# Pacing of the later embedding gathers on the Pool queue, and the order of the Vector engine's work for the first two batch tiles

A Trainium2 kernel in raw Bass, reviewed for correctness before it was run.

## The reference

~~~python
import numpy as np
import jax
import jax.numpy as jnp
def _softmax(x, axis=-1):
    return jax.nn.softmax(x, axis=axis)
def _gelu(x):
    return jax.nn.gelu(x, approximate=True)
def _silu(x):
    return jax.nn.silu(x)
def _sigmoid(x):
    return jax.nn.sigmoid(x)
def _layernorm(x, axis=-1, eps=1e-05):
    m = jnp.mean(x, axis=axis, keepdims=True)
    v = jnp.var(x, axis=axis, keepdims=True)
    return (x - m) / jnp.sqrt(v + eps)
def _scatter_add(tgt, idx, src, axis=0):
    return tgt.at[idx].add(src)
def _segment_sum(src, seg, n):
    return jax.ops.segment_sum(src, seg, n)
kernel_name = 'mk_dlrm_tower_d1_rec_r8_6b107f'
def setup_inputs(seed: int=0):
    np.random.seed(seed)
    _w = jnp.asarray
    def _rec_inputs():
        import jax
        import jax.numpy as jnp
        _tk = jax.random.key(seed)
        ids = jnp.stack([jax.random.randint(jax.random.fold_in(_tk, 200 + f), (512,), 0, v, jnp.int32) for f, v in enumerate([125000, 12500, 1000, 12500, 1000, 1250, 1000, 12500, 1250, 1250, 12500, 1250, 1250, 1000, 1000, 1250, 1250, 1000, 1000, 12500, 1250, 12500, 12500, 1000, 1000, 1250])], axis=1)
        tbl_0 = 0.05 * jax.random.normal(jax.random.fold_in(_tk, 500 + 0), (125000, 128), jnp.float32)
        tbl_1 = 0.05 * jax.random.normal(jax.random.fold_in(_tk, 500 + 1), (12500, 128), jnp.float32)
        tbl_2 = 0.05 * jax.random.normal(jax.random.fold_in(_tk, 500 + 2), (1000, 128), jnp.float32)
        tbl_3 = 0.05 * jax.random.normal(jax.random.fold_in(_tk, 500 + 3), (12500, 128), jnp.float32)
        tbl_4 = 0.05 * jax.random.normal(jax.random.fold_in(_tk, 500 + 4), (1000, 128), jnp.float32)
        tbl_5 = 0.05 * jax.random.normal(jax.random.fold_in(_tk, 500 + 5), (1250, 128), jnp.float32)
        tbl_6 = 0.05 * jax.random.normal(jax.random.fold_in(_tk, 500 + 6), (1000, 128), jnp.float32)
        tbl_7 = 0.05 * jax.random.normal(jax.random.fold_in(_tk, 500 + 7), (12500, 128), jnp.float32)
        tbl_8 = 0.05 * jax.random.normal(jax.random.fold_in(_tk, 500 + 8), (1250, 128), jnp.float32)
        tbl_9 = 0.05 * jax.random.normal(jax.random.fold_in(_tk, 500 + 9), (1250, 128), jnp.float32)
        tbl_10 = 0.05 * jax.random.normal(jax.random.fold_in(_tk, 500 + 10), (12500, 128), jnp.float32)
        tbl_11 = 0.05 * jax.random.normal(jax.random.fold_in(_tk, 500 + 11), (1250, 128), jnp.float32)
        tbl_12 = 0.05 * jax.random.normal(jax.random.fold_in(_tk, 500 + 12), (1250, 128), jnp.float32)
        tbl_13 = 0.05 * jax.random.normal(jax.random.fold_in(_tk, 500 + 13), (1000, 128), jnp.float32)
        tbl_14 = 0.05 * jax.random.normal(jax.random.fold_in(_tk, 500 + 14), (1000, 128), jnp.float32)
        tbl_15 = 0.05 * jax.random.normal(jax.random.fold_in(_tk, 500 + 15), (1250, 128), jnp.float32)
        tbl_16 = 0.05 * jax.random.normal(jax.random.fold_in(_tk, 500 + 16), (1250, 128), jnp.float32)
        tbl_17 = 0.05 * jax.random.normal(jax.random.fold_in(_tk, 500 + 17), (1000, 128), jnp.float32)
        tbl_18 = 0.05 * jax.random.normal(jax.random.fold_in(_tk, 500 + 18), (1000, 128), jnp.float32)
        tbl_19 = 0.05 * jax.random.normal(jax.random.fold_in(_tk, 500 + 19), (12500, 128), jnp.float32)
        tbl_20 = 0.05 * jax.random.normal(jax.random.fold_in(_tk, 500 + 20), (1250, 128), jnp.float32)
        tbl_21 = 0.05 * jax.random.normal(jax.random.fold_in(_tk, 500 + 21), (12500, 128), jnp.float32)
        tbl_22 = 0.05 * jax.random.normal(jax.random.fold_in(_tk, 500 + 22), (12500, 128), jnp.float32)
        tbl_23 = 0.05 * jax.random.normal(jax.random.fold_in(_tk, 500 + 23), (1000, 128), jnp.float32)
        tbl_24 = 0.05 * jax.random.normal(jax.random.fold_in(_tk, 500 + 24), (1000, 128), jnp.float32)
        tbl_25 = 0.05 * jax.random.normal(jax.random.fold_in(_tk, 500 + 25), (1250, 128), jnp.float32)
        _rk = jax.random.fold_in(_tk, 7)
        r_dense_features = -0.000520686 + 1.00062 * jax.random.normal(jax.random.fold_in(_rk, 101), (512, 128), jnp.float32)
        W_top1 = 0.0405887 * jax.random.normal(jax.random.fold_in(_tk, 801), (607, 512), jnp.float32)
        W_top2 = 0.0441942 * jax.random.normal(jax.random.fold_in(_tk, 802), (512, 256), jnp.float32)
        W_top3 = 0.0625 * jax.random.normal(jax.random.fold_in(_tk, 803), (256, 1), jnp.float32)
        b_top1 = jnp.zeros((512,), jnp.float32)
        b_top2 = jnp.zeros((256,), jnp.float32)
        return (r_dense_features, ids, tbl_0, tbl_1, tbl_2, tbl_3, tbl_4, tbl_5, tbl_6, tbl_7, tbl_8, tbl_9, tbl_10, tbl_11, tbl_12, tbl_13, tbl_14, tbl_15, tbl_16, tbl_17, tbl_18, tbl_19, tbl_20, tbl_21, tbl_22, tbl_23, tbl_24, tbl_25, W_top1, b_top1, W_top2, b_top2, W_top3)
    r_dense_features, ids, tbl_0, tbl_1, tbl_2, tbl_3, tbl_4, tbl_5, tbl_6, tbl_7, tbl_8, tbl_9, tbl_10, tbl_11, tbl_12, tbl_13, tbl_14, tbl_15, tbl_16, tbl_17, tbl_18, tbl_19, tbl_20, tbl_21, tbl_22, tbl_23, tbl_24, tbl_25, W_top1, b_top1, W_top2, b_top2, W_top3 = _rec_inputs()
    def _L0_rec_setup():
        import jax, jax.numpy as jnp
        import numpy as np
        B, F, D = (2048, 26, 128)
        key = jax.random.key(seed)
        k1, k2 = jax.random.split(key)
        dense_features = jax.random.normal(k1, (B, D), dtype=jnp.float32)
        sparse_values = jax.random.normal(k2, (B, F, D), dtype=jnp.float32)
        return {'dense_features': dense_features, 'sparse_values': sparse_values}
    _L0_rec_all = _L0_rec_setup()
    _L0_rec_in = {k: v for k, v in _L0_rec_all.items() if k in ()}
    del _L0_rec_all
    return {'r_dense_features': r_dense_features, 'ids': ids, 'tbl_0': tbl_0, 'tbl_1': tbl_1, 'tbl_2': tbl_2, 'tbl_3': tbl_3, 'tbl_4': tbl_4, 'tbl_5': tbl_5, 'tbl_6': tbl_6, 'tbl_7': tbl_7, 'tbl_8': tbl_8, 'tbl_9': tbl_9, 'tbl_10': tbl_10, 'tbl_11': tbl_11, 'tbl_12': tbl_12, 'tbl_13': tbl_13, 'tbl_14': tbl_14, 'tbl_15': tbl_15, 'tbl_16': tbl_16, 'tbl_17': tbl_17, 'tbl_18': tbl_18, 'tbl_19': tbl_19, 'tbl_20': tbl_20, 'tbl_21': tbl_21, 'tbl_22': tbl_22, 'tbl_23': tbl_23, 'tbl_24': tbl_24, 'tbl_25': tbl_25, 'W_top1': W_top1, 'b_top1': b_top1, 'W_top2': W_top2, 'b_top2': b_top2, 'W_top3': W_top3}
def reference(r_dense_features, ids, tbl_0, tbl_1, tbl_2, tbl_3, tbl_4, tbl_5, tbl_6, tbl_7, tbl_8, tbl_9, tbl_10, tbl_11, tbl_12, tbl_13, tbl_14, tbl_15, tbl_16, tbl_17, tbl_18, tbl_19, tbl_20, tbl_21, tbl_22, tbl_23, tbl_24, tbl_25, W_top1, b_top1, W_top2, b_top2, W_top3):
    import jax
    import jax.numpy as jnp
    def _L0_rec_ref(dense_features, sparse_values):
        import jax, jax.numpy as jnp
        import numpy as np
        B, F, D = (2048, 26, 128)
        sd = jnp.einsum('bfd,bd->bf', sparse_values, dense_features)
        ss = jnp.einsum('bfd,bgd->bfg', sparse_values, sparse_values)
        iu, ju = jnp.triu_indices(F, k=1)
        pairs = ss[:, iu, ju]
        return jnp.concatenate([dense_features, sd, pairs], axis=1)
    e = jnp.stack([tbl_0[ids[:, 0]], tbl_1[ids[:, 1]], tbl_2[ids[:, 2]], tbl_3[ids[:, 3]], tbl_4[ids[:, 4]], tbl_5[ids[:, 5]], tbl_6[ids[:, 6]], tbl_7[ids[:, 7]], tbl_8[ids[:, 8]], tbl_9[ids[:, 9]], tbl_10[ids[:, 10]], tbl_11[ids[:, 11]], tbl_12[ids[:, 12]], tbl_13[ids[:, 13]], tbl_14[ids[:, 14]], tbl_15[ids[:, 15]], tbl_16[ids[:, 16]], tbl_17[ids[:, 17]], tbl_18[ids[:, 18]], tbl_19[ids[:, 19]], tbl_20[ids[:, 20]], tbl_21[ids[:, 21]], tbl_22[ids[:, 22]], tbl_23[ids[:, 23]], tbl_24[ids[:, 24]], tbl_25[ids[:, 25]]], axis=1)
    z = _L0_rec_ref(r_dense_features, e)
    z = z.reshape(z.shape[0], -1)
    h = jnp.concatenate([z, r_dense_features], axis=1)
    h = jnp.maximum(h @ W_top1 + b_top1, 0.0)
    h = jnp.maximum(h @ W_top2 + b_top2, 0.0)
    y = h @ W_top3
    return y
_drawn_inputs = setup_inputs
def setup_inputs(seed=0):
    import zlib
    import numpy as np
    out = dict(_drawn_inputs(seed))
    spreads = {'b_top1': (0.0, 0.1), 'b_top2': (0.0, 0.1)}
    factors = {}
    for name, (base, spread) in spreads.items():
        noise = np.random.default_rng([zlib.crc32(name.encode()), seed]).standard_normal(out[name].shape)
        drawn = base * np.exp(spread * noise) if base else spread * noise
        out[name] = jnp.asarray(drawn.astype(out[name].dtype))
    for name, factor in factors.items():
        out[name] = (out[name] * factor).astype(out[name].dtype)
    return out
~~~

## The kernel before

This version passed the check below.

~~~python
from contextlib import ExitStack
import numpy as np
import concourse.bass as bass
from concourse import mybir
F32 = mybir.dt.float32
F32R = mybir.dt.float32r
I32 = mybir.dt.int32
I16 = mybir.dt.int16
ALU = mybir.AluOpType
ACT = mybir.ActivationFunctionType
P = 128
BATCH, DIM, FIELDS = 512, 128, 26
TILES = BATCH // P
SLOTS = FIELDS + 1
HALF = (SLOTS - 1) // 2
ETS = SLOTS + 1
H1, H2 = 512, 256
ONEHOT = [2, 4, 6, 13, 14, 17, 18, 23, 24, 5, 8, 9]
CHUNKS = [8, 8, 8, 8, 8, 8, 8, 8, 8, 10, 10, 10]
NOH = len(ONEHOT)
CH_MAX = max(CHUNKS)
ROW_COLS = CH_MAX
GATHERED = [f for f in range(FIELDS) if f not in ONEHOT]
GROUP = [4, 4, 3, 3]
GROUPS = len(GROUP)
GROUP_AT = [sum(GROUP[:i]) for i in range(GROUPS + 1)]
DENSE_SLOT = 23
SET_SLOT = [0, 2, 4, 6, 8, 10]
GROUP_SLOT = [12, 16, 20, 24]
assert GROUP_AT[-1] == len(GATHERED) and SLOTS % 2 == 1
RAWS = 3
SETS = [[0, 1], [2, 3], [4, 5], [6, 7], [8, 9], [10, 11]]
SET_COUNT = len(SETS)
def unit_columns(u):
    n = [CHUNKS[j] for j in SETS[u // 2]]
    half, rest = min(n) // 2, (min(n) + max(n)) // 2
    cs = [*range(half), *range(min(n), rest)] if u % 2 == 0 else [*range(half, min(n)), *range(rest, max(n))]
    return [(c, s) for c in cs for s in range(len(n)) if c < n[s]]
UNITS = 2 * SET_COUNT
COLS = [unit_columns(u) for u in range(UNITS)]
COLS_MAX = max(len(q) for q in COLS)
MARKS = [[(c, [x for x, _ in q].index(c), [s for x, s in q if x == c][0], [x for x, _ in q].count(c))
          for c in sorted({x for x, _ in q})] for q in COLS]
TURN_BANKS = 3
PARTS = 8
ACT_MARKS = [0, 1, 1, 1, 1, 0, 1, 1, 1, 1, 1, 1]
ACT_AT = [3, 3, 3, 3, 3, 3, 3, 3, 3, 3, 4, 4]
def by_act(u, m):
    return ACT_AT[u] <= m < ACT_AT[u] + ACT_MARKS[u]
DVE_MARKS = [len(MARKS[u]) - ACT_MARKS[u] for u in range(UNITS)]
NEAR = SLOTS - HALF
ZCH = 3
ZF = SLOTS // ZCH
ZK = ZF * HALF
AHEAD = ZF + HALF
BLK = 32
QUADS = P // BLK
NT1, NT2 = H1 // P, H2 // P
def slot_fields():
    at = {DENSE_SLOT: 0}
    for slot, fields in zip(SET_SLOT, SETS):
        at.update({slot + s: 1 + ONEHOT[j] for s, j in enumerate(fields)})
    at.update({GROUP_SLOT[i] + k: 1 + GATHERED[GROUP_AT[i] + k] for i in range(GROUPS) for k in range(GROUP[i])})
    return [at[slot] for slot in range(SLOTS)]
def w1_pair_rows():
    of = slot_fields()
    rows = []
    for f in range(SLOTS):
        for step in range(1, HALF + 1):
            a, b = sorted((of[f], of[(f + step) % SLOTS]))
            if a == 0:
                rows.append(DIM + b - 1)
            else:
                i, j = a - 1, b - 1
                rows.append(DIM + FIELDS + i * FIELDS - i * (i + 1) // 2 + j - i - 1)
    return rows
def dlrm_tower(nc, ids, ids_oh, dense_t, oh_tables, tables, w1_pairs, w1_dense, w2, w3, b1, b2, ident, rows, out):
    ctx = ExitStack()
    with ctx:
        def sb(name, shape, dt=F32):
            return ctx.enter_context(nc.sbuf_tensor(name, shape, dt))
        def psum(name, shape):
            return ctx.enter_context(nc.psum_tensor(name, shape, F32))
        def sem(name):
            return ctx.enter_context(nc.semaphore(name))
        ids_sb = sb("ids_sb", [P, TILES * FIELDS], I32)
        ids_bc = sb("ids_bc", [P, NOH, BATCH], I16)
        ident_sb = sb("ident_sb", [P, P])
        rows_sb = sb("rows_sb", [P, 2 * ROW_COLS + 1])
        raw = sb("raw", [P, RAWS, COLS_MAX * DIM])
        hi = sb("hi", [P, 2, COLS_MAX * DIM], F32R)
        lo = sb("lo", [P, 2, COLS_MAX * DIM], F32R)
        onehot = sb("onehot", [P, 2, COLS_MAX * BATCH], F32R)
        dist = sb("dist", [P, 2 * BATCH])
        vecs = sb("vecs", [P, BATCH, ETS])
        dense = sb("dense", [P, BATCH])
        got = sb("got", [P, TILES, len(GATHERED), DIM])
        zfull = sb("zfull", [P, SLOTS + HALF, BLK])
        pairs = sb("pairs", [P, SLOTS, HALF])
        zt = sb("zt", [ZK, ZCH, P])
        w1p_sb = sb("w1p_sb", [ZK, ZCH, H1])
        w1d_sb = sb("w1d_sb", [P, 2, H1])
        w2_sb = sb("w2_sb", [P, NT1, H2])
        w3_sb = sb("w3_sb", [P, NT2])
        b1_sb = sb("b1_sb", [P, NT1])
        b2_sb = sb("b2_sb", [P, NT2])
        h1 = sb("h1", [P, 2, NT1, P])
        h2 = dist[:].rearrange("p (m b) -> p m b", m=NT2)
        y_sb = sb("y_sb", [P, TILES])
        turn_ps = [psum(f"turn_ps{i}", [P, 512]) for i in range(TURN_BANKS)]
        gram_banks = psum("gram_ps", [P, 2, 512])
        gram_ps = gram_banks[:].rearrange("p s (b g) -> p (s b) g", g=BLK)
        zt_ps = psum("zt_ps", [P, 512])
        h1_banks = psum("h1_ps", [P, 2, 512])
        h1_ps = [h1_banks[:, i, :] for i in range(2)]
        set_banks = [gram_banks, h1_banks]
        h1_at = [[h1_ps[t % 2][:, n * P:(n + 1) * P] for n in range(NT1)] for t in range(TILES - 1)]
        h2_at = [[h1_ps[t % 2][:, m * P:(m + 1) * P] for m in range(NT2)] for t in range(TILES - 1)]
        h1_at.append([turn_ps[1 + n // 2][:, n % 2 * P:(n % 2 + 1) * P] for n in range(NT1)])
        h2_at.append([turn_ps[1 + m][:, 0:P] for m in range(NT2)])
        y_ps = zt_ps[:, ZCH * P:ZCH * P + TILES]
        zt0_ps = turn_ps[0][0:ZK, 0:P]
        ids_in = sem("ids_in")
        rows_in = sem("rows_in")
        bc_in = [sem(f"bc_in{k}") for k in range(SET_COUNT)]
        table_in = [sem(f"table_in{u}") for u in range(UNITS)]
        table0_in = sem("table0_in")
        ident_in = sem("ident_in")
        dense_in = sem("dense_in")
        weights_in = sem("weights_in")
        dense_moved = sem("dense_moved")
        gathered = [[sem(f"gathered{t}_{i}") for i in range(GROUPS)] for t in range(TILES)]
        hi_ready = sem("hi_ready")
        lo_ready = sem("lo_ready")
        oh_dve = sem("oh_dve")
        dist_ready = sem("dist_ready")
        oh_act = sem("oh_act")
        looked_up = sem("looked_up")
        fixed_ready = sem("fixed_ready")
        turned = sem("turned")
        vecs_moved = sem("vecs_moved")
        gram_done = sem("gram_done")
        z_ready = sem("z_ready")
        near_ready = sem("near_ready")
        pairs_ready = sem("pairs_ready")
        zt_done = sem("zt_done")
        zt_ready = sem("zt_ready")
        zt0_ready = sem("zt0_ready")
        w1_summed = sem("w1_summed")
        h1_done = sem("h1_done")
        h1a_ready = sem("h1a_ready")
        h1b_ready = sem("h1b_ready")
        h2_done = sem("h2_done")
        h2_ready = sem("h2_ready")
        h2_far_ready = sem("h2_far_ready")
        y_done = sem("y_done")
        y_ready = sem("y_ready")
        out_done = sem("out_done")
        def walk(f0, f1):
            z = zfull[:]
            return bass.AP(z.tensor, z.offset + BLK + (BLK + 1) * f0, [z.ap[0], [BLK + 1, f1 - f0], [BLK, HALF]])
        def width(u):
            return len(COLS[u]) * DIM
        def dve_marks(u, m):
            return sum(DVE_MARKS[:u]) + sum(not by_act(u, i) for i in range(m))
        def act_marks(u, m):
            return sum(ACT_MARKS[:u]) + sum(by_act(u, i) for i in range(m))
        def mark_of(u, q):
            return [c for c, _, _, _ in MARKS[u]].index(COLS[u][q][0])
        def columns(u, m):
            c, q, s, n = MARKS[u][m]
            j = SETS[u // 2][s]
            there = onehot[:, u % 2, q * BATCH:(q + n) * BATCH].rearrange("p (n b) -> p n b", n=n)
            return there, ids_bc[:, j:j + n, :]
        block = ctx.enter_context(nc.Block())
        @block.sync
        def _(sp):
            half = width(0) // 2
            sp.dma_start(ids_sb[:], ids).then_inc(ids_in, 16)
            sp.dma_start(ids_bc[:, 0:len(SETS[0]), :], ids_oh[0:len(SETS[0])].rearrange("(o j) b -> o j b", o=1).to_broadcast(
                [P, len(SETS[0]), BATCH])).then_inc(bc_in[0], 16)
            sp.dma_start(raw[:, 0, 0:half], oh_tables[0][:, 0:half]).then_inc(table0_in, 16)
            sp.dma_start(raw[:, 0, half:width(0)], oh_tables[0][:, half:]).then_inc(table_in[0], 16)
            for u in range(1, UNITS):
                if u >= RAWS:
                    sp.wait_ge(lo_ready, u - RAWS + 1)
                sp.dma_start(raw[:, u % RAWS, 0:width(u)], oh_tables[u]).then_inc(table_in[u], 16)
                if u == 1:
                    sp.dma_start(ident_sb[:], ident).then_inc(ident_in, 16)
                if u % 2 == 1 and u < UNITS - 1:
                    k = u // 2 + 1
                    j, n = SETS[k][0], len(SETS[k])
                    sp.dma_start(ids_bc[:, j:j + n, :], ids_oh[j:j + n].rearrange("(o j) b -> o j b", o=1).to_broadcast(
                        [P, n, BATCH])).then_inc(bc_in[k], 16)
            sp.dma_start(dense[:], dense_t).then_inc(dense_in, 16)
            for there, here in ((w1p_sb, w1_pairs), (w1d_sb, w1_dense), (w2_sb, w2), (w3_sb, w3), (b1_sb, b1), (b2_sb, b2)):
                sp.dma_start(there[:], here).then_inc(weights_in, 16)
            sp.wait_ge(y_ready, 1)
            sp.dma_start(out, y_sb[:]).then_inc(out_done, 16)
            sp.wait_ge(out_done, 16)
        @block.gpsimd
        def _(pool):
            pool.wait_ge(ids_in, 16)
            for t in range(TILES):
                for i, k in ((i, k) for i in range(GROUPS) for k in range(GROUP_AT[i], GROUP_AT[i + 1])):
                    at = t * FIELDS + GATHERED[k]
                    nc.gpsimd.indirect_dma_start(
                        out=got[:, t, k, :], out_offset=None, in_=tables[k],
                        in_offset=bass.IndirectOffsetOnAxis(ap=ids_sb[:, at:at + 1], axis=0),
                    ).then_inc(gathered[t][i], 16)
        @block.scalar
        def _(act):
            half = width(0) // 2
            act.dma_start(rows_sb[:], rows).then_inc(rows_in, 16)
            def split(u):
                if u >= 2:
                    act.wait_ge(looked_up, u - 1)
                if u == 0:
                    act.wait_ge(table0_in, 16)
                    nc.scalar.activation(hi[:, 0, 0:half], raw[:, 0, 0:half], ACT.Copy).then_inc(hi_ready, 1)
                    act.wait_ge(table_in[0], 16)
                    nc.scalar.activation(hi[:, 0, half:width(0)], raw[:, 0, half:width(0)], ACT.Copy).then_inc(hi_ready, 1)
                else:
                    act.wait_ge(table_in[u], 16)
                    nc.scalar.activation(hi[:, u % 2, 0:width(u)], raw[:, u % RAWS, 0:width(u)], ACT.Copy).then_inc(hi_ready, 1)
            def mark(u):
                act.wait_ge(rows_in, 16)
                act.wait_ge(bc_in[u // 2], 16)
                for m in range(ACT_AT[u], ACT_AT[u] + ACT_MARKS[u]):
                    c, _, _, fields = MARKS[u][m]
                    there, row_numbers = columns(u, m)
                    far = dist[:, 0:fields * BATCH].rearrange("p (n b) -> p n b", n=fields)
                    n = act_marks(u, m)
                    if n > 0:
                        act.wait_ge(oh_act, n)
                    nc.scalar.activation(far, row_numbers, ACT.Square, bias=rows_sb[:, ROW_COLS + c:ROW_COLS + c + 1]
                                         ).then_inc(dist_ready, 1)
                    act.wait_ge(dist_ready, n + 1)
                    nc.scalar.activation(there, far, ACT.Relu, bias=rows_sb[:, 2 * ROW_COLS:], scale=-1.0
                                         ).then_inc(oh_act, 1)
            def move_looked_up(k, b0=0, b1=BATCH):
                act.wait_ge(looked_up, 2 * k + 2)
                at, n = SET_SLOT[k], len(SETS[k])
                nc.scalar.activation(vecs[:, b0:b1, at:at + n], set_banks[k % 2][:, 0:n, b0:b1].rearrange("d s b -> d b s"),
                                     ACT.Copy).then_inc(fixed_ready, 1)
            def move_group(t, i):
                act.wait_ge(turned, GROUPS * t + i + 1)
                nc.scalar.activation(
                    vecs[:, t * P:(t + 1) * P, GROUP_SLOT[i]:GROUP_SLOT[i] + GROUP[i]],
                    turn_ps[(GROUPS * t + i) % TURN_BANKS][:, 0:GROUP[i] * P].rearrange("d (s b) -> d b s", s=GROUP[i]),
                    ACT.Copy).then_inc(vecs_moved, 1)
            def relu_h1a(t):
                act.wait_ge(h1_done, 2 * t + 1)
                for n in range(NT1 // 2):
                    nc.scalar.activation(h1[:, t % 2, n, :], h1_at[t][n], ACT.Relu, bias=b1_sb[:, n:n + 1]).then_inc(h1a_ready, 1)
            def relu_h2(t, ms=range(NT2)):
                act.wait_ge(h2_done, NT2 * t + ms[-1] + 1)
                for m in ms:
                    nc.scalar.activation(h2[:, m, t * P:(t + 1) * P], h2_at[t][m], ACT.Relu, bias=b2_sb[:, m:m + 1]
                                         ).then_inc(h2_ready, 1)
            def near_pairs(t):
                act.wait_ge(z_ready, 2 * t + 1)
                if t > 0:
                    act.wait_ge(zt_done, t)
                nc.scalar.activation(pairs[:, 0:NEAR, :], walk(0, NEAR), ACT.Copy).then_inc(near_ready, 1)
            split(0)
            mark(0)
            split(1)
            mark(1)
            split(2)
            mark(2)
            move_looked_up(0)
            move_group(0, 0)
            split(3)
            mark(3)
            split(4)
            mark(4)
            move_looked_up(1)
            move_group(0, 1)
            split(5)
            mark(5)
            move_group(0, 2)
            split(6)
            mark(6)
            move_looked_up(2)
            move_group(0, 3)
            split(7)
            mark(7)
            split(8)
            mark(8)
            move_looked_up(3)
            move_group(1, 0)
            split(9)
            mark(9)
            move_group(1, 1)
            split(10)
            mark(10)
            move_looked_up(4)
            move_group(1, 2)
            split(11)
            mark(11)
            move_looked_up(5, 0, P)
            move_looked_up(5, P, BATCH)
            move_group(1, 3)
            act.wait_ge(weights_in, 6 * 16)
            move_group(2, 0)
            near_pairs(0)
            near_pairs(1)
            move_group(2, 1)
            relu_h2(0)
            move_group(2, 2)
            move_group(2, 3)
            relu_h2(1)
            move_group(3, 0)
            near_pairs(2)
            move_group(3, 1)
            move_group(3, 2)
            move_group(3, 3)
            act.wait_ge(z_ready, 2 * (TILES - 1) + 1)
            act.wait_ge(zt_done, TILES - 1)
            nc.scalar.activation(pairs[:, 0:ZF, :], walk(0, ZF), ACT.Copy).then_inc(near_ready, 1)
            act.wait_ge(z_ready, 2 * (TILES - 1) + 2)
            nc.scalar.activation(pairs[:, ZF:NEAR, :], walk(ZF, NEAR), ACT.Copy).then_inc(near_ready, 1)
            act.wait_ge(zt_done, TILES)
            nc.scalar.activation(zt[:, 0, :], zt0_ps, ACT.Copy).then_inc(zt0_ready, 1)
            relu_h2(2)
            relu_h1a(TILES - 1)
            relu_h2(TILES - 1, [0])
            act.wait_ge(y_done, 1)
            nc.scalar.activation(y_sb[:], y_ps, ACT.Copy).then_inc(y_ready, 1)
        @block.vector
        def _(dve):
            dve.wait_ge(rows_in, 16)
            for u in range(UNITS):
                if u % 2 == 0:
                    dve.wait_ge(bc_in[u // 2], 16)
                if u >= 2:
                    dve.wait_ge(looked_up, u - 1)
                for m, (c, _, _, _) in enumerate(MARKS[u]):
                    if by_act(u, m):
                        continue
                    there, row_numbers = columns(u, m)
                    nc.vector.tensor_scalar(there, row_numbers, rows_sb[:, c:c + 1], None, ALU.is_equal).then_inc(oh_dve, 1)
                dve.wait_ge(hi_ready, u + 2)
                nc.vector.tensor_tensor(lo[:, u % 2, 0:width(u)], raw[:, u % RAWS, 0:width(u)],
                                        hi[:, u % 2, 0:width(u)], ALU.subtract).then_inc(lo_ready, 1)
            dve.wait_ge(dense_in, 16)
            nc.vector.tensor_copy(vecs[:, :, DENSE_SLOT], dense[:]).then_inc(dense_moved, 1)
            dve.wait_ge(weights_in, 6 * 16)
            nc.vector.tensor_tensor(w1d_sb[:, 0, :], w1d_sb[:, 0, :], w1d_sb[:, 1, :], ALU.add).then_inc(w1_summed, 1)
            def pair_products(t):
                dve.wait_ge(gram_done, t + 1)
                if t > 0:
                    dve.wait_ge(near_ready, t)
                    dve.wait_ge(pairs_ready, t)
                nc.vector.transpose(zfull[:, 0:SLOTS, :], gram_ps[:, :, 0:SLOTS].rearrange("q b g -> q g b")
                                    ).then_inc(z_ready, 1)
                nc.vector.transpose(zfull[:, SLOTS:, :], gram_ps[:, :, 0:HALF].rearrange("q b g -> q g b")
                                    ).then_inc(z_ready, 1)
                dve.wait_ge(z_ready, 2 * t + 2)
                if t > 0:
                    dve.wait_ge(zt_done, t)
                nc.vector.tensor_copy(pairs[:, NEAR:, :], walk(NEAR, SLOTS)).then_inc(pairs_ready, 1)
            def zt_copy(t):
                dve.wait_ge(zt_done, t + 1)
                if t > 0:
                    dve.wait_ge(h1_done, 2 * t)
                nc.vector.tensor_copy(zt[:].rearrange("k c b -> k (c b)"), zt_ps[0:ZK, 0:ZCH * P]
                                      ).then_inc(zt_ready, 1)
            def relu_h1b(t, ns=range(NT1)):
                dve.wait_ge(h1_done, 2 * t + 2)
                for n in ns:
                    nc.vector.tensor_scalar(h1[:, t % 2, n, :], h1_at[t][n], b1_sb[:, n:n + 1], 0.0, ALU.add, ALU.max
                                            ).then_inc(h1b_ready, 1)
            def relu_h2_far(t):
                dve.wait_ge(h2_done, NT2 * t + 2)
                nc.vector.tensor_scalar(h2[:, 1, t * P:(t + 1) * P], h2_at[t][1], b2_sb[:, 1:2], 0.0, ALU.add, ALU.max
                                        ).then_inc(h2_far_ready, 1)
            pair_products(0)
            zt_copy(0)
            pair_products(1)
            relu_h1b(0)
            zt_copy(1)
            relu_h1b(1)
            pair_products(2)
            zt_copy(2)
            relu_h1b(2)
            dve.wait_ge(gram_done, TILES)
            dve.wait_ge(near_ready, TILES - 1)
            dve.wait_ge(pairs_ready, TILES - 1)
            for row, g0, g1 in ((0, 0, AHEAD), (AHEAD, AHEAD, SLOTS), (SLOTS, 0, HALF)):
                nc.vector.transpose(zfull[:, row:row + g1 - g0, :], gram_ps[:, :, g0:g1].rearrange("q b g -> q g b")
                                    ).then_inc(z_ready, 1)
            dve.wait_ge(z_ready, 2 * (TILES - 1) + 3)
            dve.wait_ge(zt_done, TILES - 1)
            nc.vector.tensor_copy(pairs[:, NEAR:, :], walk(NEAR, SLOTS)).then_inc(pairs_ready, 1)
            dve.wait_ge(zt_done, TILES + 1)
            dve.wait_ge(h1_done, 2 * (TILES - 1))
            nc.vector.tensor_copy(zt[:, 1:, :].rearrange("k c b -> k (c b)"), zt_ps[0:ZK, P:ZCH * P]).then_inc(zt_ready, 1)
            relu_h1b(TILES - 1, range(NT1 // 2, NT1))
            relu_h2_far(TILES - 1)
        @block.tensor
        def _(pe):
            def look_up(u):
                banks = set_banks[u // 2 % 2]
                if u >= 4 and u % 2 == 0:
                    pe.wait_ge(fixed_ready, u // 2 - 1)
                for q, (c, s) in enumerate(COLS[u]):
                    m = mark_of(u, q)
                    if by_act(u, m):
                        pe.wait_ge(oh_act, act_marks(u, m) + 1)
                    else:
                        pe.wait_ge(oh_dve, dve_marks(u, m) + 1)
                    if q == 0:
                        pe.wait_ge(hi_ready, u + 2 if u > 0 else 1)
                    if u == 0 and q == len(COLS[0]) // 2:
                        pe.wait_ge(hi_ready, 2)
                    nc.tensor.matmul(banks[:, s, :], hi[:, u % 2, q * DIM:(q + 1) * DIM],
                                     onehot[:, u % 2, q * BATCH:(q + 1) * BATCH], start=(c == 0), stop=False)
                pe.wait_ge(lo_ready, u + 1)
                for q, (c, s) in enumerate(COLS[u]):
                    last = nc.tensor.matmul(banks[:, s, :], lo[:, u % 2, q * DIM:(q + 1) * DIM],
                                            onehot[:, u % 2, q * BATCH:(q + 1) * BATCH], start=False,
                                            stop=(c == CHUNKS[SETS[u // 2][s]] - 1))
                last.then_inc(looked_up, 1)
            def turn_group(t, i):
                n = GROUPS * t + i
                pe.wait_ge(gathered[t][i], 16 * GROUP[i])
                if n >= TURN_BANKS:
                    pe.wait_ge(vecs_moved, n + 1 - TURN_BANKS)
                for k in range(GROUP[i]):
                    last = nc.tensor.transpose(turn_ps[n % TURN_BANKS][:, k * P:(k + 1) * P], got[:, t, GROUP_AT[i] + k, :],
                                               ident_sb[:])
                last.then_inc(turned, 1)
            def gram(t, part=0, parts=1):
                if part == 0:
                    pe.wait_ge(vecs_moved, GROUPS * t + GROUPS)
                    if t > 0:
                        pe.wait_ge(z_ready, 2 * t)
                for b in range(BLK * part // parts, BLK * (part + 1) // parts):
                    for j in range(QUADS):
                        v = vecs[:, t * P + BLK * j + b, 0:SLOTS]
                        last = nc.tensor.matmul(gram_ps[BLK * j:BLK * j + SLOTS, b, 0:SLOTS], v, v,
                                                start=True, stop=True)
                if part == parts - 1:
                    last.then_inc(gram_done, 1)
            def turn_pairs(t, c0=0):
                pe.wait_ge(near_ready, t + 1 if c0 == 0 else t + 2)
                for c in range(c0, ZCH):
                    if ZF * (c + 1) > NEAR >= ZF * c:
                        pe.wait_ge(pairs_ready, t + 1)
                    last = nc.tensor.transpose(zt_ps[0:ZK, c * P:(c + 1) * P],
                                               pairs[:, ZF * c:ZF * (c + 1), :].rearrange("b f s -> b (f s)"),
                                               ident_sb[:])
                last.then_inc(zt_done, 1)
            def first_of_bank(t, n):
                return n == 0 or (t == TILES - 1 and n == NT1 // 2)
            def layer1_dense(t, parts=range(NT1)):
                for n in parts:
                    nc.tensor.matmul(h1_at[t][n], w1d_sb[:, 0, n * P:(n + 1) * P], dense[:, t * P:(t + 1) * P],
                                     start=first_of_bank(t, n), stop=False, skip_group_check=True)
            def layer1_pairs(t, parts=range(NT1), c0=0):
                pe.wait_ge(zt_ready, t + 1)
                for n in parts:
                    for c in range(c0, ZCH):
                        last = nc.tensor.matmul(h1_at[t][n], w1p_sb[:, c, n * P:(n + 1) * P], zt[:, c, :],
                                                start=False, stop=(c == ZCH - 1), skip_group_check=True)
                    if n % 2 == 1:
                        last.then_inc(h1_done, 1)
            def layer2(t):
                one_bank = t < TILES - 1
                for m in range(NT2):
                    for n in range(NT1):
                        if m == 0 and n == 0:
                            if one_bank:
                                pe.wait_ge(h1b_ready, NT1 * (t + 1))
                            else:
                                pe.wait_ge(h1a_ready, NT1 // 2)
                        if m == 0 and n >= NT1 // 2 and not one_bank:
                            pe.wait_ge(h1b_ready, NT1 * t + n - NT1 // 2 + 1)
                        last = nc.tensor.matmul(h2_at[t][m], w2_sb[:, n, m * P:(m + 1) * P], h1[:, t % 2, n, :],
                                                start=(n == 0 and not (one_bank and m > 0)), stop=(n == NT1 - 1),
                                                skip_group_check=True)
                    last.then_inc(h2_done, 1)
            def layer3(t):
                for m in range(NT2):
                    if t == TILES - 1 and m == NT2 - 1:
                        pe.wait_ge(h2_far_ready, 1)
                    else:
                        pe.wait_ge(h2_ready, NT2 * t + m + 1)
                    last = nc.tensor.matmul(y_ps[:, t:t + 1], h2[:, m, t * P:(t + 1) * P], w3_sb[:, m:m + 1],
                                            start=(m == 0), stop=(m == NT2 - 1))
                if t == TILES - 1:
                    last.then_inc(y_done, 1)
            look_up(0)
            look_up(1)
            pe.wait_ge(ident_in, 16)
            turn_group(0, 0)
            look_up(2)
            look_up(3)
            turn_group(0, 1)
            look_up(4)
            turn_group(0, 2)
            look_up(5)
            turn_group(0, 3)
            look_up(6)
            look_up(7)
            turn_group(1, 0)
            look_up(8)
            turn_group(1, 1)
            look_up(9)
            turn_group(1, 2)
            look_up(10)
            look_up(11)
            turn_group(1, 3)
            pe.wait_ge(fixed_ready, SET_COUNT)
            pe.wait_ge(dense_moved, 1)
            gram(0, 0, PARTS)
            pe.wait_ge(weights_in, 6 * 16)
            pe.wait_ge(w1_summed, 1)
            gram(0, 1, PARTS)
            pe.wait_ge(fixed_ready, SET_COUNT + 1)
            layer1_dense(0, [0])
            gram(0, 2, PARTS)
            gram(0, 3, PARTS)
            layer1_dense(0, [1])
            gram(0, 4, PARTS)
            gram(0, 5, PARTS)
            layer1_dense(0, [2])
            gram(0, 6, PARTS)
            layer1_dense(0, [3])
            gram(0, 7, PARTS)
            turn_group(2, 0)
            layer1_dense(1, [0, 1])
            gram(1, 0, PARTS)
            gram(1, 1, PARTS)
            layer1_dense(1, [2])
            gram(1, 2, PARTS)
            gram(1, 3, PARTS)
            turn_pairs(0)
            gram(1, 4, PARTS)
            gram(1, 5, PARTS)
            layer1_dense(1, [3])
            gram(1, 6, PARTS)
            gram(1, 7, PARTS)
            layer1_pairs(0)
            turn_pairs(1)
            turn_group(2, 1)
            layer1_pairs(1)
            layer2(0)
            turn_group(2, 2)
            turn_group(2, 3)
            layer2(1)
            pe.wait_ge(h2_ready, NT2)
            gram(2, 0, PARTS)
            gram(2, 1, PARTS)
            layer1_dense(2, [0])
            gram(2, 2, PARTS)
            gram(2, 3, PARTS)
            layer1_dense(2, [1])
            gram(2, 4, PARTS)
            gram(2, 5, PARTS)
            layer1_dense(2, [2])
            gram(2, 6, PARTS)
            layer1_dense(2, [3])
            gram(2, 7, PARTS)
            turn_group(3, 0)
            layer3(0)
            layer3(1)
            turn_pairs(2)
            turn_group(3, 1)
            layer1_pairs(2)
            turn_group(3, 2)
            turn_group(3, 3)
            pe.wait_ge(vecs_moved, GROUPS * (TILES - 1) + 2)
            layer1_dense(3, [0])
            gram(3, 0, PARTS)
            gram(3, 1, PARTS)
            layer1_dense(3, [1])
            gram(3, 2, PARTS)
            gram(3, 3, PARTS)
            layer1_dense(3, [2])
            gram(3, 4, PARTS)
            gram(3, 5, PARTS)
            layer1_dense(3, [3])
            gram(3, 6, PARTS)
            gram(3, 7, PARTS)
            layer2(2)
            pe.wait_ge(near_ready, TILES)
            nc.tensor.transpose(zt0_ps, pairs[:, 0:ZF, :].rearrange("b f s -> b (f s)"), ident_sb[:]).then_inc(zt_done, 1)
            turn_pairs(TILES - 1, 1)
            pe.wait_ge(zt0_ready, 1)
            for n in range(NT1):
                nc.tensor.matmul(h1_at[TILES - 1][n], w1p_sb[:, 0, n * P:(n + 1) * P], zt[:, 0, :],
                                 start=False, stop=False, skip_group_check=True)
            layer1_pairs(TILES - 1, c0=1)
            layer3(2)
            layer2(TILES - 1)
            layer3(TILES - 1)
def kernel(**inputs):
    import concourse.bacc as bacc
    from concourse.bass_utils import run_bass_kernel_spmd
    a = {k: np.asarray(v) for k, v in inputs.items()}
    ids = a["ids"]
    w1 = a["W_top1"]
    row_of = (np.arange(P)[:, None] + P * np.arange(CH_MAX)[None, :]).astype(np.float32)
    rows = np.concatenate([row_of, -row_of, np.ones((P, 1), np.float32)], axis=1)
    arrays = {
        "ids": ids.reshape(P, TILES * FIELDS),
        "ids_oh": np.concatenate([ids[:, f].reshape(P, TILES).T.reshape(BATCH) for f in ONEHOT]).reshape(NOH, BATCH).astype(np.int16),
        "dense_t": a["r_dense_features"].reshape(P, TILES, DIM).transpose(2, 1, 0).reshape(DIM, BATCH),
        "w1_pairs": w1[w1_pair_rows()].reshape(ZCH, ZK, H1).transpose(1, 0, 2),
        "w1_dense": np.stack([w1[:DIM], w1[-DIM:]], axis=1),
        "w2": a["W_top2"].reshape(NT1, P, H2).transpose(1, 0, 2),
        "w3": a["W_top3"].reshape(NT2, P).T,
        "b1": a["b_top1"].reshape(NT1, P).T,
        "b2": a["b_top2"].reshape(NT2, P).T,
        "ident": np.eye(P, dtype=np.float32),
        "rows": rows,
    }
    padded = [np.concatenate([a[f"tbl_{f}"], np.zeros((n * P - len(a[f"tbl_{f}"]), DIM), np.float32)])
              for f, n in zip(ONEHOT, CHUNKS)]
    for u in range(UNITS):
        arrays[f"oh_{u}"] = np.concatenate([padded[SETS[u // 2][s]][c * P:(c + 1) * P] for c, s in COLS[u]], axis=1)
    for f in GATHERED:
        arrays[f"tbl_{f}"] = a[f"tbl_{f}"]
    arrays = {k: np.ascontiguousarray(v) for k, v in arrays.items()}
    nc = bacc.Bacc("TRN2", target_bir_lowering=False, num_devices=1)
    d = {k: nc.dram_tensor(k, v.shape, mybir.dt.from_np(v.dtype), kind="ExternalInput").ap()
         for k, v in arrays.items()}
    y = nc.dram_tensor("y", (BATCH, 1), F32, kind="ExternalOutput").ap()
    dlrm_tower(nc, d["ids"], d["ids_oh"], d["dense_t"], [d[f"oh_{u}"] for u in range(UNITS)],
               [d[f"tbl_{f}"] for f in GATHERED], d["w1_pairs"], d["w1_dense"], d["w2"], d["w3"],
               d["b1"], d["b2"], d["ident"], d["rows"], y.rearrange("(p t) o -> p (t o)", t=TILES))
    r = run_bass_kernel_spmd(nc, [arrays], core_ids=[0])
    return r.results[0]["y"]
~~~

## The change

The change spaces out the late indirect gathers. From gather 36 of 56 on, the Pool engine clears a private 512-column scratch tile before each gather, so the gathers take DMA time in smaller bursts while the one-hot tables are still loading. On the Vector engine, the copy of tile 1's transposed pair products now precedes the layer-1 bias and ReLU of tile 0. The Tensor engine can then start `layer1_pairs(1)` earlier, before `layer2(0)` needs the ReLU results.

~~~diff
--- before.py
+++ after.py
@@ -41,8 +41,9 @@
 COLS_MAX = max(len(q) for q in COLS)
 MARKS = [[(c, [x for x, _ in q].index(c), [s for x, s in q if x == c][0], [x for x, _ in q].count(c))
           for c in sorted({x for x, _ in q})] for q in COLS]
 TURN_BANKS = 3
+RESTS_FROM = 36
 PARTS = 8
 ACT_MARKS = [0, 1, 1, 1, 1, 0, 1, 1, 1, 1, 1, 1]
 ACT_AT = [3, 3, 3, 3, 3, 3, 3, 3, 3, 3, 4, 4]
 def by_act(u, m):
@@ -106,8 +107,9 @@
         b2_sb = sb("b2_sb", [P, NT2])
         h1 = sb("h1", [P, 2, NT1, P])
         h2 = dist[:].rearrange("p (m b) -> p m b", m=NT2)
         y_sb = sb("y_sb", [P, TILES])
+        rest = sb("rest", [P, 512])
         turn_ps = [psum(f"turn_ps{i}", [P, 512]) for i in range(TURN_BANKS)]
         gram_banks = psum("gram_ps", [P, 2, 512])
         gram_ps = gram_banks[:].rearrange("p s (b g) -> p (s b) g", g=BLK)
         zt_ps = psum("zt_ps", [P, 512])
@@ -203,8 +205,10 @@
             pool.wait_ge(ids_in, 16)
             for t in range(TILES):
                 for i, k in ((i, k) for i in range(GROUPS) for k in range(GROUP_AT[i], GROUP_AT[i + 1])):
                     at = t * FIELDS + GATHERED[k]
+                    if t * len(GATHERED) + k >= RESTS_FROM:
+                        nc.gpsimd.memset(rest[:], 0.0)
                     nc.gpsimd.indirect_dma_start(
                         out=got[:, t, k, :], out_offset=None, in_=tables[k],
                         in_offset=bass.IndirectOffsetOnAxis(ap=ids_sb[:, at:at + 1], axis=0),
                     ).then_inc(gathered[t][i], 16)
@@ -378,10 +382,10 @@
                                         ).then_inc(h2_far_ready, 1)
             pair_products(0)
             zt_copy(0)
             pair_products(1)
+            zt_copy(1)
             relu_h1b(0)
-            zt_copy(1)
             relu_h1b(1)
             pair_products(2)
             zt_copy(2)
             relu_h1b(2)
~~~

## The check

The check is the build for the chip, then a run in the instruction-level simulator with its race detector on. The run must end, and the outputs must be finite and agree with the reference within bounds. The ways it can end:

A. it passes
B. a data race: two accesses to the same memory (SBUF, PSUM or DRAM) that nothing orders, a PSUM bank conflict among them
C. a semaphore race: a wait that different increments can meet, or an increment or clear that is not ordered with a wait and can change what the wait sees
D. deadlock or hang: instructions wait on each other for ever, whether the build finds the cycle, the simulator stops, or the run times out
E. NaN or inf turns up in an output or on the way
F. wrong values: finite, but they differ from the reference by more than the check allows
G. a read of memory that was never written or still holds another tile's data, or an access out of bounds
H. the build refuses the kernel: no space, an operand or instruction that the hardware rules do not allow, or a check of the builder such as low-precision accumulation
I. the chip stops the program with an error

## The review, before the run

**Scratch tile `rest` (least trust).** `nc.gpsimd.memset(rest[:], 0.0)` runs for indices 36 to 55, which is 20 writes of the same 2 KiB per partition. It has no `then_inc` and no wait between trips.
- Only Pool touches `rest` and nothing reads it, so the only conflict is Pool write after Pool write.
- The Trainium skill's GPSIMD Engine Reference says each Q7 core serves its own 16 partitions of every instruction. It also says a core starts the next instruction when its own share is finished. The hazard it names is reading partitions that another core wrote. Here the same core rewrites the same bytes with the same value.
- The doubt is whether the race detector accepts same-engine program order for write after write. The old code never relied on that outside the Tensor engine. `act.wait_ge(oh_act, n)` guards `dist`, and `dve.wait_ge(pairs_ready, t)` guards `zfull`, though both are same-engine reuse. Accumulating matmuls do rewrite PSUM without waits and passed.

**Space.** The largest SBUF tensors per partition:

| Tensor | Bytes |
|---|---|
| `vecs` | 57,344 |
| `onehot` | 40,960 |
| `got` | 28,672 |
| `raw` | 15,360 |
| `ids_bc` | 12,288 |
| `hi` and `lo` | 10,240 each |

With the rest, the old total is about 208,800 bytes. Adding 2,048 gives about 210,850. The skill's SBUF page leaves about 208 KiB after the descriptor scratch. About 2 KB stays free, which covers rounding of the small tensors. PSUM is unchanged at 3 + 2 + 1 + 2 = 8 banks.

**Gathers.** Each gather still increments `gathered[t][i]` by 16. `turn_group` waits for `16 * GROUP[i]`, the full count of its group. Destinations `got[:, t, k, :]` are distinct. A later gather only lengthens a wait, and Pool waits for nothing beyond `ids_in`, so it adds no cycle.

**Moved `zt_copy(1)`: deadlock.**
- It waits for `zt_done >= 2` and `h1_done >= 2`.
- `zt_done` 2 comes from `turn_pairs(1)`, which the Tensor engine issues after `layer1_pairs(0)` and before `layer2(0)`.
- `turn_pairs(1)` needs `near_ready` 2 and `pairs_ready` 2. The first comes from `near_pairs(1)`, issued on ACT before `relu_h2(0)`. The second comes from `pair_products(1)`, already issued on the Vector engine.
- `layer1_pairs(0)` needs only `zt_ready` 1, from `zt_copy(0)`.
- The first consumer of `relu_h1b(0)` is `layer2(0)`, which waits for `h1b_ready` 4 and stands after both `turn_pairs(1)` and `layer1_pairs(1)`. No cycle appears.

**Moved `zt_copy(1)`: data.**
- `zt`: `h1_done >= 2` means all of `layer1_pairs(0)` has read it. `layer1_pairs(1)` waits for `zt_ready` 2.
- `zt_ps`: `zt_copy(0)` finished before `turn_pairs(1)`, because `layer1_pairs(0)` waited for `zt_ready` 1. The next writers of that bank, `layer3(0)` and `turn_pairs(2)`, follow `layer1_pairs(1)` in Tensor order, so they come after `zt_copy(1)`.
- `h1_ps`: `relu_h1b(0)` may now read bank 0 while `layer1_pairs(1)` writes bank 1. These are separate 2 KiB banks. `layer2(0)` overwrites bank 0 only after `h1b_ready` 4. `layer1_dense(2)` reaches bank 0 only after `pe.wait_ge(h2_ready, NT2)`.
- `h1`: slot 0 is written by tiles 0 and 2. `relu_h1b(2)` waits for `h1_done` 6, which is raised after `layer2(0)` in Tensor order.

**Semaphores.** `relu_h1b(0)` still asks for `h1_done >= 2`, and the count may already be 4. Every increment of that semaphore comes from the Tensor engine in program order, so the wait stays meaningful. The totals of `zt_ready`, `h1b_ready` and `h1_done` are unchanged.

**Numerics and uninitialised reads.** No arithmetic changed. `rest` is never read.

Both halves close under engine order. What remains is the detector's view of the unguarded repeated memset.

A 0.62, B 0.30, C 0.01, D 0.02, E 0.005, F 0.01, G 0.005, H 0.025, I 0.005

Forecast: A.

## The result

The version failed with a data race.

~~~text
RaceCondition: Single-core race (core 0)
WRITE(rest) without proper synchronization with prior op WRITE(rest) which is Pool instruction #41, but this WRITE is only synchronized with Pool instructions through #4.
Prior Instruction I-203 :  PL Memset out=[dt.float32@rest_set:[[512, 128], [1, 512]]] mode=Const constant=0 
Current Instruction I-207 :  PL Memset out=[dt.float32@rest_set:[[512, 128], [1, 512]]] mode=Const constant=0 
~~~

## The repair

A later version passed the same check. Against the failing version:

~~~diff
--- before.py
+++ after.py
@@ -158,6 +158,7 @@
         y_done = sem("y_done")
         y_ready = sem("y_ready")
         out_done = sem("out_done")
+        rested = sem("rested")
         def walk(f0, f1):
             z = zfull[:]
             return bass.AP(z.tensor, z.offset + BLK + (BLK + 1) * f0, [z.ap[0], [BLK + 1, f1 - f0], [BLK, HALF]])
@@ -207,7 +208,10 @@
                 for i, k in ((i, k) for i in range(GROUPS) for k in range(GROUP_AT[i], GROUP_AT[i + 1])):
                     at = t * FIELDS + GATHERED[k]
                     if t * len(GATHERED) + k >= RESTS_FROM:
-                        nc.gpsimd.memset(rest[:], 0.0)
+                        rests = t * len(GATHERED) + k - RESTS_FROM
+                        if rests > 0:
+                            pool.wait_ge(rested, rests)
+                        nc.gpsimd.memset(rest[:], 0.0).then_inc(rested, 1)
                     nc.gpsimd.indirect_dma_start(
                         out=got[:, t, k, :], out_offset=None, in_=tables[k],
                         in_offset=bass.IndirectOffsetOnAxis(ap=ids_sb[:, at:at + 1], axis=0),
~~~

## Which parts matter

Each of these was run through the same check:

- only the part of the repair at lines 161 to 161 (from `def walk(f0, f1):`) of the failing version: failed with a data race, as before

## Why

**The fault.** The change puts `nc.gpsimd.memset(rest[:], 0.0)` in the Pool loop under `if t * len(GATHERED) + k >= RESTS_FROM:`. There are 14 gathered fields and 4 tiles, so the index runs from 0 to 55. With `RESTS_FROM = 36` the memset is issued 20 times. Each memset writes the whole of the one `rest` buffer.

The memset carries no `then_inc`. The only wait in the Pool block is `pool.wait_ge(ids_in, 16)`, ahead of the loop, and it concerns a DMA issued by SP. The gathers increment `gathered[t][i]`, but only the Tensor engine waits for those semaphores. Nothing therefore tells Pool that an earlier memset has finished before it starts a later one.

**The message.** The tool names two Pool memsets, I-203 and I-207, both over the full `rest` extent. The later one writes without synchronization with the earlier one, which is Pool instruction #41. The later one counts as "only synchronized with Pool instructions through #4". That fits a loop in which Pool never waits on anything Pool itself did: position in the instruction stream gave no credit for completion.

This agrees with the Trainium skill's GPSIMD Engine Reference. Completion of a Pool instruction gates whatever waits on its semaphore, and does not hold back the next Pool instruction.

**The repair.** It adds a semaphore `rested`, attaches `.then_inc(rested, 1)` to every memset, and places `pool.wait_ge(rested, rests)` before every memset but the first. `rests` runs from 0 to 19. Before the memset numbered `rests`, exactly `rests` increments can have been made, so the wait is met only when all earlier memsets have completed. There are 20 increments and 19 waits, for 1 through 19. Pool is the only engine that raises the semaphore and the only one that waits on it. Each wait comes after the memsets it counts in Pool's order, so it cannot block for ever.

The declaration `rested = sem("rested")` was run alone and failed with a data race, as before. The cure therefore needs the loop hunk, whose effective lines are the increment and the wait; the declaration only supplies the name. Neither line of that pair was run without the other. The guard `if rests > 0:` merely skips a wait for zero.

**Cure or silence.** The repair adds a real order between the writes and hides nothing from the check. The order does not change any result the kernel uses: every memset stores 0.0 in the same bytes, and nothing reads `rest`.

**What has nothing to do with it.** Moving `zt_copy(1)` ahead of `relu_h1b(0)` is untouched by the repair and remains in the version that passed. The gathers, their destinations and their semaphores are also unchanged.

**What is not settled.** The message does not say which loop trips I-203 and I-207 belong to, since one gather may build into several instructions. It does not explain which instruction #4 is. Whether a separate scratch buffer for each memset would also pass is not run. No timing was shown, so the effect of the added waits on the pacing is unknown.

## On a chip

Probably only the checker objects. By the Trainium skill's GPSIMD Engine Reference each Q7 core serves its own 16 partitions of every instruction, and by the code every memset writes the same zeros to a buffer that nothing reads, so overlapping memsets would leave the same bytes. No chip run is shown.

## The review in hindsight

The review named the right place and the right cause: 20 memsets of `rest` with "no `then_inc` and no wait between trips". It gave a data race 0.30 and then chose A.

The step that went wrong was leaving "whether the race detector accepts same-engine program order for write after write" open and then concluding "Both halves close under engine order." It leaned on "Accumulating matmuls do rewrite PSUM without waits and passed". That is evidence about the Tensor engine only, and it was carried over to Pool unchecked.

The code pointed the other way, and the review quoted it. On ACT, `act.wait_ge(oh_act, n)` guards `dist`; on the Vector engine, `dve.wait_ge(pairs_ready, t)` guards `zfull`. Both order an engine against its own earlier work. The Pool block has one wait, on `ids_in`, and nothing in it reports a memset's completion.

Showing that the bytes come out the same answers whether values go wrong. It does not answer whether anything orders the two writes, which is what a race check tests.

The clearance of the moved `zt_copy(1)` stands, since that order is kept in the passing version.

## What to carry to other kernels

When an instruction off the Tensor engine is repeated over one scratch buffer in hand-synchronized code, look for a wait on a completion semaphore or an explicit drain between the repeats, even on one engine and even if nothing reads the buffer. The race detector reported two Pool memsets of identical zeros, so harmless values and program order did not satisfy it there. Do not carry over what passes on the Tensor engine to Pool. A semaphore the engine raises on each write and waits for before the next one passed here.
